# A change to a kernel

A Trainium2 kernel in raw Bass. Each change is traced through the code before it is run; then its result is given, and at the end why.

## The inputs

The reference program's inputs, by name, type and shape:

~~~text
x: float32 [64, 32, 128]
ctx_1024: float32 [64, 257, 128]
L0_xattn_wq: float32 [128, 1024]
L0_xattn_wk: float32 [128, 1024]
L0_xattn_wv: float32 [128, 1024]
L0_xattn_wo: float32 [1024, 128]
L0_xattn_bo: float32 [128]
L0_xattn_w1: float32 [128, 512]
L0_xattn_b1: float32 [512]
L0_xattn_w2: float32 [512, 128]
L0_xattn_b2: float32 [128]
L0_xattn_ln1_g: float32 [128]
L0_xattn_ln1_b: float32 [128]
L0_xattn_ln2_g: float32 [128]
L0_xattn_ln2_b: float32 [128]
L0_attn_Wq: float32 [8, 16, 128, 64]
L0_attn_bq: float32 [8, 16, 64]
L0_attn_Wk: float32 [8, 16, 128, 64]
L0_attn_bk: float32 [8, 16, 64]
L0_attn_Wv: float32 [8, 16, 128, 64]
L0_attn_bv: float32 [8, 16, 64]
L0_attn_Wo: float32 [8, 1024, 128]
L0_attn_bo: float32 [8, 128]
L0_attn_ln1_s: float32 [8, 128]
L0_attn_ln1_b: float32 [8, 128]
L0_attn_W1: float32 [8, 128, 512]
L0_attn_b1: float32 [8, 512]
L0_attn_W2: float32 [8, 512, 128]
L0_attn_b2: float32 [8, 128]
L0_attn_ln2_s: float32 [8, 128]
L0_attn_ln2_b: float32 [8, 128]
L0_ffn_w_gate: float32 [512, 128]
L0_ffn_w_up: float32 [512, 128]
L0_ffn_w_down: float32 [128, 512]
L1_xattn_Wq: float32 [128, 128]
L1_xattn_Wk: float32 [128, 128]
L1_xattn_Wv: float32 [128, 128]
L1_xattn_Wp: float32 [128, 128]
L1_xattn_focusing_factor: float32 []
L1_attn_Wq: float32 [128, 128]
L1_attn_Wk: float32 [128, 128]
L1_attn_Wv: float32 [128, 128]
L1_ffn_router_w: float32 [128, 8]
L1_ffn_gate_proj: float32 [8, 128, 352]
L1_ffn_up_proj: float32 [8, 128, 352]
L1_ffn_down_proj: float32 [8, 352, 128]
~~~

## The kernel

This version passes the check below. Parts that the changes do not touch are left out, as marked.

~~~python
from contextlib import ExitStack, contextmanager
import numpy as np
import concourse.bass as bass
from concourse import mybir
P = 128
B, S, D = 64, 32, 128
TOK = B * S
HALF = TOK // 2
BANK = 512
F32 = mybir.dt.float32
BF16 = mybir.dt.bfloat16
F32R = mybir.dt.float32r
# ... lines 13 to 15 left out
LAYERS = 8
HK = 16 * 64
CH = HK // P
FF = 512
FCH = FF // P
C_QKV, C_WO, C_W1, C_W2 = 0, 3 * HK, 3 * HK + CH * D, 3 * HK + CH * D + FF
WCOLS = C_W2 + FCH * D
C_BQ, C_BK, C_BV, C_BO, C_S1, C_B1, C_BF1, C_BF2, C_S2, C_B2 = 0, 8, 16, 24, 25, 26, 27, 31, 32, 33
# ... lines 24 to 35 left out
def wait_past(eng, sem, value):
    if isinstance(value, int) and value <= 0:
        return
    eng.wait_ge(sem, value)
def wait_ahead(eng, sem, value):
    if isinstance(value, int) and value <= 0:
        return
    eng.wait_ge(sem, value + 1)
# ... lines 44 to 54 left out
def layernorm_all(nc, sems, ones, eps, src, dst, psum, tmp, loads=None):
    mean_ready, centred, squared, var_ready, rstd_ready, chain, done = sems
    parts = TOK // BANK
    def of(p):
        return slice(p * BANK, (p + 1) * BANK)
# ... lines 60 to 63 left out
    with nc.Block() as block:
# ... lines 65 to 69 left out
        def _(pe):
            def mean(p):
                nc.tensor.matmul(mean_of(p), ones[:, :], src[:, of(p)], start=True, stop=True).then_inc(mean_ready, 1)
            def var(p):
                pe.wait_ge(squared, p + 1)
                nc.tensor.matmul(var_of(p), ones[:, :], tmp[:, of(p)], start=True, stop=True).then_inc(var_ready, 1)
            for p in range(3):
                mean(p)
            var(0)
            mean(3)
            for p in range(1, parts):
                var(p)
        @block.scalar
        def _(act):
            nc.scalar.preload_act_table_set(LOG_EXP)
            for p in range(parts):
                act.wait_ge(var_ready, p + 1)
                nc.scalar.activation(tmp[:, of(p)], var_of(p), ACT.Ln, bias=eps).then_inc(chain, 1)
                act.wait_ge(chain, p + 1)
                nc.scalar.activation(tmp[:, of(p)], tmp[:, of(p)], ACT.Exp, scale=-0.5).then_inc(rstd_ready, 1)
        @block.gpsimd
        def _(pool):
            for p in range(parts):
# ... lines 93 to 95 left out
        def _(dve):
            def normalise(p):
                dve.wait_ge(rstd_ready, p + 1)
                nc.vector.tensor_tensor(dst[:, of(p)], dst[:, of(p)], tmp[:, of(p)], ALU.mult).then_inc(done, 1)
            for p in range(parts):
                dve.wait_ge(mean_ready, p + 1)
                nc.vector.tensor_tensor(dst[:, of(p)], src[:, of(p)], mean_of(p), ALU.subtract).then_inc(centred, 1)
            for p in range(parts):
                normalise(p)
def l0_attention(nc, x_in, consts, layers_dram):
    with ExitStack() as ctx:
        def sb(name, shape, dt=F32):
            return ctx.enter_context(nc.sbuf_tensor("a_" + name, shape, dt))
        sem = ctx.enter_context(semaphores(nc, "a_"))
        ones, eps5, eps6 = consts["mean"], consts["eps5"], consts["eps6"]
        tile_q, tile_k, tile_v, tile_t = (ctx.enter_context(nc.psum_tensor(f"a_ps{i}", [P, HALF], F32))
# ... lines 112 to 114 left out
        att = sb("att", [P, 2, CH, HALF])
# ... lines 116 to 119 left out
        den = sb("den", [P, 2, HALF])
        num = sb("num", [P, 2, HALF])
# ... lines 122 to 124 left out
        z = sb("z", [P, HALF])
        x1 = sb("x1", [P, HALF])
        hid = sb("hid", [P, FCH, HALF])
        w_loaded = [sem("w_loaded0"), sem("w_loaded1")]
        def first_layers(sp):
            for par in range(2):
                sp.dma_start(w[:, par, :], layers_dram[par]).then_inc(w_loaded[par], 16)
        ln_sems = [sem(n) for n in ("ln_mean", "ln_centred", "ln_squared", "ln_var", "ln_rstd", "ln_chain", "ln_normed")]
        layernorm_all(nc, ln_sems, ones, eps5, x_in, x,
                      [tile_q, tile_k, tile_v, tile_t], att[:, 0, 0:2, :].rearrange("p a b -> p (a b)"), first_layers)
        q_ready, k_ready, v_ready = sem("q_ready"), sem("k_ready"), sem("v_ready")
        q_parts, k_parts = sem("q_parts"), sem("k_parts")
        q_elu, q_feat, k_feat = sem("q_elu"), sem("q_feat"), sem("k_feat")
        kv_prod, k_summed, kv_summed = sem("kv_prod"), sem("k_summed"), sem("kv_summed")
        d_ready, n_ready = sem("d_ready"), sem("n_ready")
        d_log, d_inv, att_done = sem("d_log"), sem("d_inv"), sem("att_done")
        wo_done, w2_done = sem("wo_done"), sem("w2_done")
        gelu_done, hid_ready, hid_gelu = sem("gelu_done"), sem("hid_ready"), sem("hid_gelu")
        z_added, mean_done, z_centred = sem("z_added"), sem("mean_done"), sem("z_centred")
# ... lines 144 to 149 stand in the diff
            return w[:, par, C_BIAS + c:C_BIAS + c + 1]
        def bank(ap, j):
            return ap[:, j * BANK:(j + 1) * BANK]
        def all_windows(eng, window, tail_alone):
            window(0, 0, 0, False)
            with eng.Fori(0, (LAYERS - 2) // 2) as pair:
                for par in range(2):
                    window(4 * pair + 2 * par + 1, par, 1, True)
                    window(4 * pair + 2 * par + 2, 1 - par, 0, True)
            last = 2 * LAYERS - 3
# ... lines 160 to 166 stand in the diff
                with sp.Fori(0, (LAYERS - 2) // 2) as pair:
                    for par in range(2):
                        wait_ahead(sp, affine, 8 * pair + 4 * par + 4)
# ... lines 170 to 176 stand in the diff
                    for j in range(2):
                        t0 = half * HALF + j * BANK
# ... lines 179 to 194 stand in the diff
                    for j in range(2):
                        last = nc.tensor.matmul(bank(tile_t, j), ones[:, :], bank(z, j), start=True, stop=True)
                    last.then_inc(mean_done, 1)
                def var(k):
                    pe.wait_ge(z_squared, k + 1)
                    for j in range(2):
# ... lines 201 to 211 stand in the diff
                        last = nc.tensor.matmul(bank(tile, j), col(par, C_W1 + c * P, P), bank(x1, j), start=True, stop=True)
                    last.then_inc(hid_ready, 1)
                def ffn_down(v, par, j):
                    pe.wait_ge(hid_gelu, 4 * v + 4)
                    for c in range(FCH):
                        last = nc.tensor.matmul(bank(tile_t, j), col(par, C_W2 + c * D, D),
                                                bank(hid[:, c, :], j), start=(c == 0), stop=(c == FCH - 1))
# ... lines 219 to 267 stand in the diff
            @block.scalar
# ... lines 269 to 288 stand in the diff
                    wait_ahead(act, normed, 2 * v)
                    wait_ahead(act, wo_done, v + 1)
                    nc.scalar.activation(g[:, :], tile_t[:, :], ACT.Gelu_apprx_tanh, bias=bias(par, C_BO)).then_inc(gelu_done, 1)
                    log_exp_again()
                def log_exp_again():
                    nc.scalar.preload_act_table_set(LOG_EXP)
                def square(k):
                    act.wait_ge(z_centred, k + 1)
                    nc.scalar.activation(g[:, :], z[:, :], ACT.Square).then_inc(z_squared, 1)
                def rsqrt(k):
                    act.wait_ge(var_done, k + 1)
                    nc.scalar.activation(g[:, :], tile_t[:, :], ACT.Ln, bias=eps6).then_inc(var_log, 1)
                    wait_ahead(act, var_log, k + 1)
# ... lines 302 to 308 stand in the diff
                    log_exp_again()
                def gelu_down(v, par):
                    wait_ahead(act, normed, 2 * v + 1)
                    wait_ahead(act, w2_done, v + 1)
# ... lines 313 to 433 stand in the diff
                    pool.wait_ge(kv_summed, n + 1)
                    nc.gpsimd.tensor_tensor(by_batch(num[:, b, :]), by_batch(qf[:, b, :]),
                                            bcast(kvsum[:, b, :], S), ALU.mult).then_inc(n_ready, 1)
                unit(0, 0)
                unit(1, 1)
                with pool.Fori(1, CH * LAYERS) as pair:
                    for b in range(2):
                        unit(2 * pair + b, b)
TILES = TOK // P
ROUND = 1.5 * 2.0 ** 23
def l0_ffn(nc, x_in, consts, dram):
    with ExitStack() as ctx:
        def sb(name, shape, dt=F32):
            return ctx.enter_context(nc.sbuf_tensor("f_" + name, shape, dt))
        sem = ctx.enter_context(semaphores(nc, "f_"))
        ones, ident, eps5 = consts["mean"], consts["ident"], consts["eps5"]
        banks = [ctx.enter_context(nc.psum_tensor(f"f_ps{i}", [P, HALF], F32)) for i in range(4)]
        xn = sb("xn", [P, TOK])
# ... lines 452 to 455 left out
        layernorm_all(nc, ln_sems, ones, eps5, x_in, xn, banks, tmp,
# ... lines 457 to 467 left out
        scale = sb("scale", [P, TILES])
# ... lines 469 to 481 left out
        with nc.Block() as block:
            @block.tensor
            def _(pe):
# ... lines 485 to 488 left out
                nc.tensor.matmul(banks[2][:, 0:3], ones, wsum[:, :], start=True, stop=True).then_inc(wsum_read, 1)
# ... lines 490 to 500 left out
            def _(dve):
# ... lines 502 to 508 left out
                c.done(nc.vector.reciprocal(scale[:, :], amax[:, :]))
                c.done(nc.vector.tensor_scalar(scale[:, :], scale[:, :], 127.0, None, ALU.mult))
                c.done(nc.vector.reciprocal(back[:, :], scale[:, :]))
                xr = tmp[:, :].rearrange("p (t c) -> p t c", c=P)
                for i in range(2):
                    c.done(nc.vector.tensor_tensor(xr[:, 8 * i:8 * i + 8, :], wide(i),
                                                   bcast(scale[:, 8 * i:8 * i + 8], P), ALU.mult))
# ... lines 516 to 536 left out
        with nc.Block() as block:
            @block.tensor
            def _(pe):
# ... lines 540 to 546 left out
                with pe.Fori(0, TILES // 2) as i:
                    for b in range(2):
                        pe.wait_ge(h_quant, 2 * i + (b + 1))
                        turned = banks[2][:, b * FF:(b + 1) * FF].bitcast(BF16)
                        for c in range(FCH):
                            last = nc.tensor.transpose(turned[:, c * P:(c + 1) * P], hq[:, b, c * P:(c + 1) * P], identb[:, :])
                        last.then_inc(h_turned, 1)
                    for b in range(2):
                        pe.wait_ge(h_kept, 2 * i + (b + 1))
                        pe.wait_ge(y_free, 2 * i + (b + 1))
                        for c in range(FCH):
                            last = nc.tensor.matmul(banks[3][:, b * BANK:b * BANK + P], hqt[:, b, c * P:(c + 1) * P],
                                                    wt[:, 2, c * P:(c + 1) * P], start=(c == 0), stop=(c == FCH - 1))
# ... lines 560 to 565 left out
            def _(act):
                with act.Fori(0, TILES // 2) as i:
                    for b in range(2):
# ... lines 569 to 571 left out
                        nc.scalar.activation(gate[:, b, :], banks[b][:, 0:FF], ACT.Silu,
                                             scale=gback[:, bass.ds(t, 1)]).then_inc(gated, 1)
# ... lines 574 to 581 left out
            def _(dve):
# ... lines 583 to 601 left out
                with dve.Fori(0, TILES // 2) as i:
                    for b in range(2):
                        t = 2 * i + b
                        ht = h[:, bass.ds(t, 1), :].rearrange("p t c -> p (t c)")
                        nc.vector.tensor_scalar(hr[:, b, :], ht, scale[:, bass.ds(t, 1)], ROUND, ALU.mult, ALU.add).then_inc(h_rounded, 1)
# ... lines 607 to 620 left out
def pack_ffn(a):
    down = a["L0_ffn_w_down"].T.reshape(FCH, P, D).transpose(1, 0, 2).reshape(P, 1, FF)
    return {"ffnw": np.ascontiguousarray(np.concatenate(
        [a["L0_ffn_w_gate"].T.reshape(P, 1, FF), a["L0_ffn_w_up"].T.reshape(P, 1, FF), down], axis=1))}
EXPERTS = 8
# ... lines 626 to 637 left out
def l1_moe(nc, x_in, consts, dram):
    with ExitStack() as ctx:
        def sb(name, shape, dt=F32):
            return ctx.enter_context(nc.sbuf_tensor("m_" + name, shape, dt))
        sem = ctx.enter_context(semaphores(nc, "m_"))
        ones, ident, eps5 = consts["mean"], consts["ident"], consts["eps5"]
# ... lines 644 to 656 left out
        layernorm_all(nc, ln_sems, ones, eps5, x_in, xn, banks, tmp, first_loads)
# ... lines 658 to 669 left out
        hid = sb("hid", [P, 2, 3, HALF])
# ... lines 671 to 678 left out
        with nc.Block() as block:
# ... lines 680 to 692 left out
            def _(act):
                act.wait_ge(shifted, 1)
                nc.scalar.activation(prob[:, :, :], prob[:, :, :], ACT.Exp).then_inc(exped, 1)
# ... lines 696 to 700 left out
            def _(dve):
# ... lines 702 to 705 left out
                nc.vector.tensor_tensor(prob[:, :, :], sc, bcast(red[:, :], EXPERTS), ALU.subtract).then_inc(shifted, 1)
# ... lines 707 to 717 left out
        def bank(ap, j):
            return ap[:, j * BANK:(j + 1) * BANK]
# ... lines 720 to 730 left out
        with nc.Block() as block:
# ... lines 732 to 739 left out
            def _(pe):
# ... lines 741 to 774 left out
                def down(k, par, half):
                    pe.wait_ge(hid_lo_done, 3 * k + 3)
                    wait_ahead(pe, added, k)
                    for j in range(2):
                        for c, (f0, fn) in enumerate(ECH):
                            last = product(bank(tile_o, j), weights(par, E_DOWN + c * D, D, fn),
                                           (hid_hi[0:fn, half, c, :], hid_lo[0:fn, half, c, :]),
                                           slice(j * BANK, (j + 1) * BANK), start=(c == 0), stop=(c == 2))
                    last.then_inc(down_done, 1)
# ... lines 784 to 788 left out
            def _(act):
# ... lines 790 to 792 left out
                def hid_high(k, half, c):
                    fn = ECH[c][1]
                    act.wait_ge(hid_done, 3 * k + (c + 1))
                    nc.scalar.activation(hid_hi[0:fn, half, c, :], hid[0:fn, half, c, :], ACT.Copy).then_inc(hid_hi_done, 1)
# ... lines 797 to 837 left out
            def _(dve):
# ... lines 839 to 857 left out
                def down(k, par, half):
                    wait_ahead(dve, down_done, k + 1)
                    t = slice(half * HALF, (half + 1) * HALF)
                    nc.vector.tensor_tensor(x_in[:, t], x_in[:, t], tile_o[:, :], ALU.add).then_inc(added, 1)
# ... lines 862 to 869 left out
def pack_moe(a):
    down = np.zeros((EXPERTS, 3 * P, D), np.float32)
    down[:, :EF] = a["L1_ffn_down_proj"]
    down = down.reshape(EXPERTS, 3, P, D).transpose(0, 2, 1, 3).reshape(EXPERTS, P, 3 * D)
# ... lines 874 to 886 left out
def l1_attention(nc, x_in, consts, dram):
    with ExitStack() as ctx:
        def sb(name, shape, dt=F32):
            return ctx.enter_context(nc.sbuf_tensor("t_" + name, shape, dt))
        sem = ctx.enter_context(semaphores(nc, "t_"))
        ones, eps5 = consts["mean"], consts["eps5"]
# ... lines 893 to 897 left out
        with ExitStack() as inner:
            def sbi(name, shape, dt=F32):
                return inner.enter_context(nc.sbuf_tensor("t_" + name, shape, dt))
# ... lines 901 to 1114 left out
CT = 2
# ... lines 1116 to 1129 left out
def q_phase(nc, sem, x_in, consts, dram, w, w_loaded, vec, q_res, qn, wvo, wk_hi, wk_lo):
    with ExitStack() as inner:
        def sbi(name, shape, dt=F32):
            return inner.enter_context(nc.sbuf_tensor("x_" + name, shape, dt))
        ones, ident, eps5, back8 = consts["mean"], consts["ident"], consts["eps5"], consts["ln256"]
# ... lines 1135 to 1170 left out
        with nc.Block() as block:
# ... lines 1172 to 1261 left out
            def _(act):
                nc.scalar.preload_act_table_set(LOG_EXP)
                def square(t):
                    act.wait_ge(q_ready, t + 1)
                    wait_past(act, ss_ready, t - 1)
                    nc.scalar.activation(sq[:, t % 2, :], q_ps[t % 2][:, :], ACT.Square).then_inc(q_squared, 1)
                def rsqrt(t):
                    act.wait_ge(ss_kept, t + 1)
                    nc.scalar.activation(rq[:, t % 2, :], rq[:, t % 2, :], ACT.Ln, scale=NORM_SCALE).then_inc(ss_log, 1)
                    act.wait_ge(ss_log, t + 1)
                    nc.scalar.activation(rq[:, t % 2, :], rq[:, t % 2, :], ACT.Exp, scale=-0.5, bias=back8).then_inc(rq_done, 1)
# ... lines 1273 to 1319 left out
            def _(dve):
                def norm(t):
                    dve.wait_ge(q_squared, t + 1)
                    wait_past(dve, q_scaled, t - 1)
                    nc.vector.tensor_reduce(rq[:, t % 2, :], sq[:, t % 2, :].rearrange("p (h d) -> p h d", d=XDH), AX_X,
                                            ALU.add).then_inc(ss_ready, 1)
                    dve.wait_ge(ss_ready, t + 1)
                    nc.vector.tensor_scalar(rq[:, t % 2, :], rq[:, t % 2, :], NORM2_MIN, None, ALU.max).then_inc(ss_kept, 1)
                def scale(t):
# ... lines 1329 to 1380 left out
def context_loop(nc, sem, consts, dram, w, vec, q_res, qn, wvo, wk_hi, wk_lo):
    with ExitStack() as inner:
        def sbi(name, shape, dt=F32):
            return inner.enter_context(nc.sbuf_tensor("x_" + name, shape, dt))
        def bank_of(name):
            return inner.enter_context(nc.psum_tensor("x_b_" + name, [P, BANK], F32))
# ... lines 1387 to 1393 left out
        stats, mv, rstd = sbi("stats", [P, 2 * CT, 6]), sbi("mv", [P, 2 * CT, 2]), sbi("rstd", [P, 2 * CT])
# ... lines 1395 to 1425 left out
        with nc.Block() as block:
# ... lines 1427 to 1523 left out
            def _(act):
# ... lines 1525 to 1534 left out
                def square(b, c):
                    n = KCH * b + c
                    act.wait_ge(k_ready, n + 1)
                    wait_past(act, n_summed, n - 1)
                    nc.scalar.activation(sqk[:, n % 2, :], b_k[n % 2][:, :], ACT.Square).then_inc(k_squared, 1)
# ... lines 1540 to 1582 left out
            def _(dve):
# ... lines 1584 to 1603 left out
                def norm(b, c):
                    n = KCH * b + c
                    dve.wait_ge(k_squared, n + 1)
                    nc.vector.tensor_reduce(rn[:, b % 4, 8 * c:8 * c + 8], sqk[:, n % 2, :].rearrange("p (h d) -> p h d", d=XDH),
                                            AX_X, ALU.add).then_inc(n_summed, 1)
                    if c == KCH - 1:
                        dve.wait_ge(n_summed, n + 1)
                        nc.vector.tensor_scalar(rn[:, b % 4, :], rn[:, b % 4, :], NORM2_MIN, None, ALU.max).then_inc(n_kept, 1)
# ... lines 1612 to 1663 left out
def l0_xattn(nc, x_in, consts, dram):
    with ExitStack() as ctx:
        def sb(name, shape, dt=F32):
            return ctx.enter_context(nc.sbuf_tensor("x_" + name, shape, dt))
        sem = ctx.enter_context(semaphores(nc, "x_"))
        ones, ident, eps5, back8 = consts["mean"], consts["ident"], consts["eps5"], consts["ln256"]
# ... lines 1670 to 1704 left out
                    def up(t, c):
                        n = 4 * t + c
                        pe.wait_ge(xm_ready, t + 1)
                        wait_past(pe, h_gelu, n - 3)
                        nc.tensor.matmul(h_ps[c][:, :], wm[:, X_W1 + c * P:X_W1 + (c + 1) * P], xm[:, of(t)],
                                         start=True, stop=True).then_inc(h_ready, 1)
                    def down(t, c):
                        pe.wait_ge(h_gelu, 4 * t + c + 1)
                        wait_past(pe, o_added, t - 1)
                        ins = nc.tensor.matmul(o_ps[t % 2][:, :], wm[:, X_W2 + c * P:X_W2 + (c + 1) * P], hid[:, t % 2, c, :],
                                               start=(c == 0), stop=(c == 3))
                        if c == 3:
                            ins.then_inc(o_ready, 1)
# ... lines 1718 to 1744 left out
    col = lambda v: v.reshape(-1, P).T
# ... lines 1746 to 1766 left out
        ones, ident, eps5, eps6 = consts["mean"], consts["ident"], consts["eps5"], consts["eps6"]
# ... lines 1768 to 1784 left out
        scale = sb("scale", [P, UT])
# ... lines 1786 to 2130 left out
    x_in = dram("x_t", a["x"].reshape(TOK, D).T)
# ... lines 2132 to 2138 left out
~~~

## The check

Each version is built for the chip and then run in the instruction-level simulator with its race detector on. The run must end, and the outputs must be finite and agree with the reference within bounds. A version can fail by a data race, a semaphore race, a deadlock, NaN or inf, wrong values, a read of memory that it has not written, or a refusal by the build. The simulator fills memory that was never written with NaN and refuses most reads of bytes that still belong to an earlier tile. The race detector takes semaphore waits and drains, with what follows from them, as order. Queue order serves between TensorE's matmuls and transposes, except in the row-tile case below; on another engine it does not order a compute instruction's write after an earlier compute instruction's read, whatever the distance. It also counts as data races, when nothing orders them, two engines on one PSUM bank and 32-partition quadrant, reads included; two matmuls from different row tiles of one tiling mode into one bank and quadrant; and two Pool instructions in which different Q7 cores both read or both write the same 16 partitions, the cores being counted from each operand's start partition. A wait on an engine's compute instruction covers its earlier compute instructions. Most reads of SBUF or PSUM bytes last written under another tensor's name are refused, padding included.

## Change 1, to the kernel above

~~~diff
--- before.py
+++ after.py
@@ -144,6 +144,8 @@
         z_squared, var_done, var_log = sem("z_squared"), sem("var_done"), sem("var_log")
         rstd, normed, affine = sem("rstd"), sem("normed"), sem("affine")
         res_done = sem("res_done")
+        UP_TILES = (tile_t, tile_k, tile_q, tile_t)
+        LAST_UP_TILES = (tile_t, tile_k, tile_q, tile_v)
         def col(par, c, n=1):
             return w[:, par, c:c + n]
         def bias(par, c):
@@ -160,7 +162,7 @@
             window(last, 0, 1, True)
             window(last + 1, 1, 0, True)
             window(last + 2, 1, 1, True)
-            tail_alone(last + 2, 1, 1)
+            tail_alone(last + 2, 1)
         with nc.Block() as block:
             @block.sync
             def _(sp):
@@ -170,7 +172,7 @@
                         sp.dma_start(w[:, par, :], layers_dram[bass.ds(2 * pair + (par + 2), 1)].rearrange("a p c -> (a p) c")).then_inc(w_loaded[par], 16)
             @block.tensor
             def _(pe):
-                def project(n, v, par, half, u, part):
+                def project(n, par, half, u, part):
                     tile, free, ready = ((tile_q, q_parts, q_ready), (tile_k, k_parts, k_ready),
                                          (tile_v, kv_prod, v_ready))[part]
                     wait_past(pe, free, n)
@@ -179,16 +181,15 @@
                         last = nc.tensor.matmul(bank(tile, j), col(par, part * HK + u * P, P),
                                                 x[:, t0:t0 + BANK], start=True, stop=True)
                     last.then_inc(ready, 1)
-                def project_out(v, par, half, c0, c1):
-                    if c0 % 4 == 0:
-                        pe.wait_ge(att_done, 8 * v + (c0 + 4))
+                def project_out(v, par, half, c0):
+                    pe.wait_ge(att_done, 8 * v + (c0 + 2))
                     if c0 == 0:
                         wait_ahead(pe, var_log, 2 * v)
-                    for c in range(c0, c1):
+                    for c in range(c0, c0 + 2):
                         for j in range(2):
                             last = nc.tensor.matmul(bank(tile_t, j), col(par, C_WO + c * D, D),
                                                     bank(att[:, half, c, :], j), start=(c == 0), stop=(c == CH - 1))
-                    if c1 == CH:
+                    if c0 + 2 == CH:
                         last.then_inc(wo_done, 1)
                 def mean(k):
                     pe.wait_ge(z_added, k + 1)
@@ -201,11 +202,11 @@
                         last = nc.tensor.matmul(bank(tile_t, j), ones[:, :], bank(g, j), start=True, stop=True)
                     last.then_inc(var_done, 1)
                 def ffn_up(v, par, n, c):
-                    tile = (tile_t, tile_q, tile_k, tile_t)[c]
+                    tile = UP_TILES[c]
                     if c == 0:
                         wait_ahead(pe, affine, 2 * v + 1)
                     elif c < 3:
-                        pe.wait_ge((q_parts, k_parts)[c - 1], n + 1)
+                        pe.wait_ge((k_parts, q_parts)[c - 1], n + 1)
                     else:
                         pe.wait_ge(hid_gelu, 4 * v + 1)
                     for j in range(2):
@@ -219,49 +220,113 @@
                     if j:
                         last.then_inc(w2_done, 1)
                 def window(v, par, half, tail):
-                    tp = par if half else 1 - par
+                    tv, tp, th = v - 1, par if half else 1 - par, 1 - half
+                    def q_of(u):
+                        project(8 * v + u, par, half, u, 0)
+                    def k_of(u):
+                        project(8 * v + u, par, half, u, 1)
+                    def v_of(u):
+                        project(8 * v + u, par, half, u, 2)
+                    def out(c0):
+                        if tail:
+                            project_out(tv, tp, th, c0)
+                    def up(c):
+                        if tail:
+                            ffn_up(tv, tp, 8 * v + 4, c)
+                    def down(j):
+                        if tail:
+                            ffn_down(tv, tp, j)
+                    def norm(op, i):
+                        if tail:
+                            op(2 * tv + i)
+                    out(0)
+                    out(2)
                     if not half:
                         pe.wait_ge(w_loaded[par], 4 * v - 8 * par + 16)
                     wait_ahead(pe, affine, 2 * v - 2)
-                    for u in range(CH):
-                        n = 8 * v + u
-                        if tail and u == 5:
-                            pe.wait_ge(hid_gelu, 4 * v - 2)
-                        project(n, v, par, half, u, 0)
-                        if tail and u == 5:
-                            pe.wait_ge(hid_gelu, 4 * v - 1)
-                        project(n, v, par, half, u, 1)
-                        if tail and u == 6:
-                            mean(2 * v - 1)
-                        if tail and u < 2:
-                            project_out(v - 1, tp, 1 - half, 4 * u, 4 * u + 2)
-                        if tail and u == 5:
-                            ffn_down(v - 1, tp, 0)
-                        project(n, v, par, half, u, 2)
-                        if tail and u < 2:
-                            project_out(v - 1, tp, 1 - half, 4 * u + 2, 4 * u + 4)
-                        if tail and u == 2:
-                            mean(2 * v - 2)
-                        if tail and u == 3:
-                            var(2 * v - 2)
-                        if tail and u == 4:
-                            for c in range(FCH):
-                                ffn_up(v - 1, tp, n, c)
-                        if tail and u == 5:
-                            ffn_down(v - 1, tp, 1)
-                        if tail and u == 6:
-                            var(2 * v - 1)
-                def tail_alone(v, par, half):
-                    for c in range(0, CH, 4):
-                        project_out(v, par, half, c, c + 4)
-                    mean(2 * v)
-                    var(2 * v)
-                    for c in range(FCH):
-                        ffn_up(v, par, 8 * v + 7, c)
-                    for j in range(2):
-                        ffn_down(v, par, j)
-                    mean(2 * v + 1)
-                    var(2 * v + 1)
+                    k_of(0)
+                    q_of(0)
+                    out(4)
+                    q_of(1)
+                    v_of(0)
+                    k_of(1)
+                    out(6)
+                    k_of(2)
+                    q_of(2)
+                    norm(mean, 0)
+                    v_of(1)
+                    k_of(3)
+                    v_of(2)
+                    norm(var, 0)
+                    q_of(3)
+                    k_of(4)
+                    v_of(3)
+                    q_of(4)
+                    up(0)
+                    up(1)
+                    v_of(4)
+                    up(2)
+                    up(3)
+                    if tail:
+                        pe.wait_ge(hid_gelu, 4 * tv + 2)
+                    k_of(5)
+                    if tail:
+                        pe.wait_ge(hid_gelu, 4 * tv + 3)
+                    q_of(5)
+                    down(0)
+                    k_of(6)
+                    down(1)
+                    v_of(5)
+                    q_of(6)
+                    norm(mean, 1)
+                    v_of(6)
+                    k_of(7)
+                    norm(var, 1)
+                    q_of(7)
+                    v_of(7)
+                def tail_alone(v, par):
+                    def out(c, j):
+                        last = nc.tensor.matmul(bank(tile_t, j), col(par, C_WO + c * D, D), bank(att[:, 1, c, :], j),
+                                                start=(c == 0), stop=(c == CH - 1))
+                        if c == CH - 1:
+                            last.then_inc(wo_done, 1)
+                    def mean_part(i, j):
+                        pe.wait_ge(z_added, 2 * v + 2 * i + j + 1)
+                        nc.tensor.matmul(bank(tile_t, j), ones[:, :], bank(z, j), start=True, stop=True).then_inc(mean_done, 1)
+                    def var_part(i, j):
+                        pe.wait_ge(z_squared, 2 * v + 2 * i + j + 1)
+                        nc.tensor.matmul(bank(tile_t, j), ones[:, :], bank(g, j), start=True, stop=True).then_inc(var_done, 1)
+                    def up_part(j):
+                        wait_ahead(pe, affine, 2 * v + j + 1)
+                        for c in range(FCH):
+                            nc.tensor.matmul(bank(LAST_UP_TILES[c], j), col(par, C_W1 + c * P, P), bank(x1, j),
+                                             start=True, stop=True).then_inc(hid_ready, 1)
+                    def down_part(j):
+                        for c in range(FCH):
+                            pe.wait_ge(hid_gelu, 4 * v + 4 * j + c + 1)
+                            last = nc.tensor.matmul(bank(tile_t, j), col(par, C_W2 + c * D, D), bank(hid[:, c, :], j),
+                                                    start=(c == 0), stop=(c == FCH - 1))
+                        last.then_inc(w2_done, 1)
+                    wait_ahead(pe, var_log, 2 * v)
+                    for c in range(CH):
+                        pe.wait_ge(att_done, 8 * v + c + 1)
+                        for j in range(2):
+                            out(c, j)
+                    for j in range(2):
+                        mean_part(0, j)
+                    for j in range(2):
+                        var_part(0, j)
+                    pe.wait_ge(k_parts, 8 * v + 8)
+                    pe.wait_ge(q_parts, 8 * v + 8)
+                    pe.wait_ge(kv_prod, 8 * v + 8)
+                    for j in range(2):
+                        up_part(j)
+                    for j in range(2):
+                        down_part(j)
+                    for j in range(2):
+                        mean_part(1, j)
+                    for j in range(2):
+                        var_part(1, j)
                 for sem_ahead in (wo_done, w2_done):
                     pe.sem_inc(sem_ahead, 1)
                 all_windows(pe, window, tail_alone)
@@ -269,20 +334,19 @@
             def _(act):
                 def q_part(n, par, u):
                     b = u % 2
-                    wait_past(act, kv_summed, n - 1)
                     wait_past(act, n_ready, n - 1)
                     act.wait_ge(q_ready, n + 1)
                     nc.scalar.activation(eq[:, b, :], tile_q[:, :], ACT.Exp, bias=bias(par, C_BQ + u))
                     nc.scalar.activation(qf[:, b, :], tile_q[:, :], ACT.Relu, bias=bias(par, C_BQ + u)).then_inc(q_parts, 1)
                 def k_part(n, par, u):
                     b = u % 2
+                    wait_past(act, kv_summed, n - 1)
                     act.wait_ge(k_ready, n + 1)
                     nc.scalar.activation(ek[:, b, :], tile_k[:, :], ACT.Exp, bias=bias(par, C_BK + u))
                     nc.scalar.activation(kf[:, b, :], tile_k[:, :], ACT.Relu, bias=bias(par, C_BK + u)).then_inc(k_parts, 1)
-                def log_den(n, b):
+                def invert_den(n, b):
                     act.wait_ge(d_ready, n + 1)
                     nc.scalar.activation(den[:, b, :], den[:, b, :], ACT.Ln, bias=eps6).then_inc(d_log, 1)
-                def invert_den(n, b):
                     act.wait_ge(d_log, n + 1)
                     nc.scalar.activation(den[:, b, :], den[:, b, :], ACT.Exp, scale=-1.0).then_inc(d_inv, 1)
                 def gelu_out(v, par):
@@ -302,7 +366,7 @@
                     nc.scalar.activation(g[:, :], g[:, :], ACT.Exp, scale=-0.5).then_inc(rstd, 1)
                 def gelu_hidden(v, par):
                     wait_ahead(act, w2_done, v)
-                    for c, tile in enumerate((tile_t, tile_q, tile_k, tile_t)):
+                    for c, tile in enumerate(UP_TILES):
                         act.wait_ge(hid_ready, 4 * v + c + 1)
                         nc.scalar.activation(hid[:, c, :], tile[:, :], ACT.Gelu_apprx_tanh,
                                              bias=bias(par, C_BF1 + c)).then_inc(hid_gelu, 1)
@@ -313,121 +377,257 @@
                     nc.scalar.activation(g[:, :], tile_t[:, :], ACT.Gelu_apprx_tanh, bias=bias(par, C_BF2)).then_inc(gelu_done, 1)
                     log_exp_again()
                 def window(v, par, half, tail):
-                    tp = par if half else 1 - par
-                    for u in range(CH):
-                        n = 8 * v + u
-                        if tail and u == 7:
-                            rsqrt(2 * v - 1)
-                        q_part(n, par, u)
-                        if tail and u == 3:
-                            square(2 * v - 2)
-                        k_part(n, par, u)
-                        if tail and u == 6:
-                            square(2 * v - 1)
-                        if tail or u:
-                            log_den(n - 1, 1 - u % 2)
-                            invert_den(n - 1, 1 - u % 2)
-                        if tail and u == 1:
-                            gelu_out(v - 1, tp)
-                        if tail and u == 3:
-                            rsqrt(2 * v - 2)
-                        if tail and u == 4:
-                            gelu_hidden(v - 1, tp)
-                        if tail and u == 5:
-                            gelu_down(v - 1, tp)
-                def tail_alone(v, par, half):
-                    log_den(8 * v + 7, 1)
+                    tv, tp = v - 1, par if half else 1 - par
+                    def q_of(u):
+                        q_part(8 * v + u, par, u)
+                    def k_of(u):
+                        k_part(8 * v + u, par, u)
+                    def inverse(u):
+                        if tail or u >= 0:
+                            invert_den(8 * v + u, u % 2)
+                    def of_tail(op, *args):
+                        if tail:
+                            op(*args)
+                    k_of(0)
+                    q_of(0)
+                    inverse(-1)
+                    q_of(1)
+                    k_of(1)
+                    of_tail(gelu_out, tv, tp)
+                    k_of(2)
+                    q_of(2)
+                    inverse(0)
+                    of_tail(square, 2 * tv)
+                    k_of(3)
+                    of_tail(rsqrt, 2 * tv)
+                    q_of(3)
+                    k_of(4)
+                    inverse(1)
+                    q_of(4)
+                    of_tail(gelu_hidden, tv, tp)
+                    k_of(5)
+                    inverse(2)
+                    q_of(5)
+                    k_of(6)
+                    of_tail(gelu_down, tv, tp)
+                    inverse(3)
+                    q_of(6)
+                    of_tail(square, 2 * tv + 1)
+                    inverse(4)
+                    of_tail(rsqrt, 2 * tv + 1)
+                    k_of(7)
+                    inverse(5)
+                    q_of(7)
+                    inverse(6)
+                def tail_alone(v, par):
+                    def square_part(i, j):
+                        act.wait_ge(z_centred, 2 * v + 2 * i + j + 1)
+                        nc.scalar.activation(bank(g, j), bank(z, j), ACT.Square).then_inc(z_squared, 1)
+                    def rsqrt_part(i, j):
+                        k = 2 * v + 2 * i + j
+                        act.wait_ge(var_done, k + 1)
+                        nc.scalar.activation(bank(g, j), bank(tile_t, j), ACT.Ln, bias=eps6).then_inc(var_log, 1)
+                        wait_ahead(act, var_log, k + 1)
+                        nc.scalar.activation(bank(g, j), bank(g, j), ACT.Exp, scale=-0.5).then_inc(rstd, 1)
+                    def gelu_out_part(j):
+                        wait_ahead(act, wo_done, v + 1 + j)
+                        nc.scalar.activation(bank(g, j), bank(tile_t, j), ACT.Gelu_apprx_tanh,
+                                             bias=bias(par, C_BO)).then_inc(gelu_done, 1)
+                    def gelu_hidden_part(j):
+                        for c in range(FCH):
+                            act.wait_ge(hid_ready, 4 * v + 4 * j + c + 1)
+                            nc.scalar.activation(bank(hid[:, c, :], j), bank(LAST_UP_TILES[c], j), ACT.Gelu_apprx_tanh,
+                                                 bias=bias(par, C_BF1 + c)).then_inc(hid_gelu, 1)
+                    def gelu_down_part(j):
+                        wait_ahead(act, normed, 2 * v + 1 + j)
+                        wait_ahead(act, w2_done, v + 1 + j)
+                        nc.scalar.activation(bank(g, j), bank(tile_t, j), ACT.Gelu_apprx_tanh,
+                                             bias=bias(par, C_BF2)).then_inc(gelu_done, 1)
                     invert_den(8 * v + 7, 1)
-                    gelu_out(v, par)
-                    square(2 * v)
-                    rsqrt(2 * v)
-                    gelu_hidden(v, par)
-                    gelu_down(v, par)
-                    square(2 * v + 1)
-                    rsqrt(2 * v + 1)
+                    wait_ahead(act, normed, 2 * v)
+                    for j in range(2):
+                        gelu_out_part(j)
+                    log_exp_again()
+                    for j in range(2):
+                        square_part(0, j)
+                    for j in range(2):
+                        rsqrt_part(0, j)
+                    wait_ahead(act, w2_done, v)
+                    for j in range(2):
+                        gelu_hidden_part(j)
+                    for j in range(2):
+                        gelu_down_part(j)
+                    log_exp_again()
+                    for j in range(2):
+                        square_part(1, j)
+                    for j in range(2):
+                        rsqrt_part(1, j)
                 act.sem_inc(var_log, 1)
                 log_exp_again()
                 all_windows(act, window, tail_alone)
             @block.vector
             def _(dve):
-                def q_feature(n, b):
+                def clip_q(n, b):
                     dve.wait_ge(q_parts, n + 1)
                     nc.vector.tensor_scalar(eq[:, b, :], eq[:, b, :], 1.0, -1.0, ALU.min, ALU.add).then_inc(q_elu, 1)
+                def feature_q(n, b):
                     dve.wait_ge(q_elu, n + 1)
                     nc.vector.scalar_tensor_tensor(out=qf[:, b, :], in0=eq[:, b, :], scalar=1.0, in1=qf[:, b, :],
                                                    op0=ALU.add, op1=ALU.add).then_inc(q_feat, 1)
-                def kv_sums(n, par, u):
-                    b = u % 2
+                def feature_k(n, b):
                     dve.wait_ge(k_parts, n + 1)
                     nc.vector.scalar_tensor_tensor(out=kf[:, b, :], in0=ek[:, b, :], scalar=1.0, in1=kf[:, b, :],
                                                    op0=ALU.min, op1=ALU.add).then_inc(k_feat, 1)
+                def sum_k(n, b):
                     dve.wait_ge(k_feat, n + 1)
-                    wait_past(dve, n_ready, n - 1)
+                    wait_past(dve, d_ready, n - 1)
                     nc.vector.tensor_reduce(ksum[:, b, :], by_batch(kf[:, b, :]), AX_X, ALU.add).then_inc(k_summed, 1)
+                def product_kv(n, par, u):
+                    b = u % 2
+                    dve.wait_ge(k_feat, n + 1)
                     dve.wait_ge(v_ready, n + 1)
                     nc.vector.scalar_tensor_tensor(out=ek[:, b, :], in0=tile_v[:, :], scalar=bias(par, C_BV + u),
                                                    in1=kf[:, b, :], op0=ALU.add, op1=ALU.mult).then_inc(kv_prod, 1)
+                def sum_kv(n, b):
                     dve.wait_ge(kv_prod, n + 1)
+                    wait_past(dve, n_ready, n - 1)
                     nc.vector.tensor_reduce(kvsum[:, b, :], by_batch(ek[:, b, :]), AX_X, ALU.add).then_inc(kv_summed, 1)
                 def attend(n, b, half, c, v):
                     dve.wait_ge(d_inv, n + 1)
                     dve.wait_ge(n_ready, n + 1)
                     if c == 0:
                         wait_ahead(dve, wo_done, v - 1)
-                    nc.vector.tensor_tensor(att[:, half, c, :], num[:, b, :], den[:, b, :], ALU.mult).then_inc(att_done, 1)
-                def add_residual(k, resid):
+                    nc.vector.scalar_tensor_tensor(out=att[:, half, c, :], in0=num[:, b, :], scalar=1.0, in1=den[:, b, :],
+                                                   op0=ALU.mult, op1=ALU.mult).then_inc(att_done, 1)
+                def add_residual(k, resid, z_read, part=slice(0, HALF)):
                     dve.wait_ge(gelu_done, k + 1)
-                    wait_ahead(dve, affine, k)
-                    nc.vector.tensor_tensor(z[:, :], g[:, :], resid, ALU.add).then_inc(z_added, 1)
-                def centre(k):
+                    wait_ahead(dve, affine, z_read)
+                    nc.vector.scalar_tensor_tensor(out=z[:, part], in0=g[:, part], scalar=1.0, in1=resid,
+                                                   op0=ALU.mult, op1=ALU.add).then_inc(z_added, 1)
+                def centre(k, part=slice(0, HALF)):
                     dve.wait_ge(mean_done, k + 1)
-                    nc.vector.tensor_tensor(z[:, :], z[:, :], tile_t[:, :], ALU.subtract).then_inc(z_centred, 1)
-                def normalise(k, out, scale, shift):
+                    nc.vector.tensor_tensor(z[:, part], z[:, part], tile_t[:, part], ALU.subtract).then_inc(z_centred, 1)
+                def normalise(k, out, scale, shift, part=slice(0, HALF)):
                     dve.wait_ge(rstd, k + 1)
-                    nc.vector.tensor_tensor(z[:, :], z[:, :], g[:, :], ALU.mult).then_inc(normed, 1)
+                    nc.vector.scalar_tensor_tensor(out=z[:, part], in0=z[:, part], scalar=1.0, in1=g[:, part],
+                                                   op0=ALU.mult, op1=ALU.mult).then_inc(normed, 1)
                     wait_ahead(dve, normed, k + 1)
-                    nc.vector.tensor_scalar(out, z[:, :], scale, shift, ALU.mult, ALU.add).then_inc(affine, 1)
+                    nc.vector.tensor_scalar(out, z[:, part], scale, shift, ALU.mult, ALU.add).then_inc(affine, 1)
                 def x_of(half):
                     return x[:, half * HALF:(half + 1) * HALF]
                 def window(v, par, half, tail):
-                    tp = par if half else 1 - par
-                    for u in range(CH):
-                        n = 8 * v + u
-                        if tail and u == 7:
-                            normalise(2 * v - 1, x_of(1 - half), bias(tp, C_S2), bias(tp, C_B2))
-                        q_feature(n, u % 2)
-                        if tail and u == 2:
-                            add_residual(2 * v - 2, x_of(1 - half))
-                        if tail and u == 6:
-                            centre(2 * v - 1)
-                        kv_sums(n, par, u)
-                        if tail and u == 2:
-                            centre(2 * v - 2)
-                        if tail and u == 3:
-                            normalise(2 * v - 2, x1[:, :], bias(tp, C_S1), bias(tp, C_B1))
-                        if u:
-                            attend(n - 1, 1 - u % 2, half, u - 1, v)
-                        elif tail:
-                            attend(n - 1, 1, 1 - half, CH - 1, v - 1)
-                        if tail and u == 5:
-                            add_residual(2 * v - 1, x1[:, :])
-                def tail_alone(v, par, half):
-                    attend(8 * v + 7, 1, half, CH - 1, v)
-                    add_residual(2 * v, x_of(half))
-                    centre(2 * v)
-                    normalise(2 * v, x1[:, :], bias(par, C_S1), bias(par, C_B1))
-                    add_residual(2 * v + 1, x1[:, :])
-                    centre(2 * v + 1)
-                    normalise(2 * v + 1, x_of(half), bias(par, C_S2), bias(par, C_B2))
+                    tv, tp, th = v - 1, par if half else 1 - par, 1 - half
+                    def sums_k(u):
+                        sum_k(8 * v + u, u % 2)
+                    def sums_kv(u):
+                        sum_kv(8 * v + u, u % 2)
+                    def features_k(u):
+                        feature_k(8 * v + u, u % 2)
+                    def products_kv(u):
+                        product_kv(8 * v + u, par, u)
+                    def clips_q(u):
+                        clip_q(8 * v + u, u % 2)
+                    def features_q(u):
+                        feature_q(8 * v + u, u % 2)
+                    def attends(u):
+                        attend(8 * v + u, u % 2, half, u, v)
+                    features_k(0)
+                    sums_k(0)
+                    clips_q(0)
+                    if tail:
+                        attend(8 * v - 1, 1, th, CH - 1, tv)
+                    products_kv(0)
+                    clips_q(1)
+                    sums_kv(0)
+                    features_q(0)
+                    features_k(1)
+                    features_q(1)
+                    if tail:
+                        add_residual(2 * tv, x_of(th), 2 * tv)
+                    sums_k(1)
+                    features_k(2)
+                    if tail:
+                        centre(2 * tv)
+                    products_kv(1)
+                    sums_kv(1)
+                    attends(0)
+                    products_kv(2)
+                    sums_k(2)
+                    clips_q(2)
+                    features_q(2)
+                    sums_kv(2)
+                    if tail:
+                        normalise(2 * tv, x1[:, :], bias(tp, C_S1), bias(tp, C_B1))
+                    features_k(3)
+                    products_kv(3)
+                    clips_q(3)
+                    sums_k(3)
+                    features_q(3)
+                    features_k(4)
+                    attends(1)
+                    sums_kv(3)
+                    sums_k(4)
+                    products_kv(4)
+                    sums_kv(4)
+                    features_k(5)
+                    clips_q(4)
+                    sums_k(5)
+                    features_q(4)
+                    attends(2)
+                    clips_q(5)
+                    features_q(5)
+                    features_k(6)
+                    if tail:
+                        add_residual(2 * tv + 1, x1[:, :], 2 * tv + 1)
+                    products_kv(5)
+                    sums_k(6)
+                    if tail:
+                        centre(2 * tv + 1)
+                    attends(3)
+                    clips_q(6)
+                    sums_kv(5)
+                    products_kv(6)
+                    attends(4)
+                    features_q(6)
+                    if tail:
+                        normalise(2 * tv + 1, x_of(th), bias(tp, C_S2), bias(tp, C_B2))
+                    sums_kv(6)
+                    features_k(7)
+                    attends(5)
+                    sums_k(7)
+                    clips_q(7)
+                    products_kv(7)
+                    features_q(7)
+                    attends(6)
+                    sums_kv(7)
+                def tail_alone(v, par):
+                    parts = [slice(j * BANK, (j + 1) * BANK) for j in range(2)]
+                    def x_part(j):
+                        return slice(HALF + j * BANK, HALF + (j + 1) * BANK)
+                    attend(8 * v + 7, 1, 1, CH - 1, v)
+                    for j in range(2):
+                        add_residual(2 * v + j, x[:, x_part(j)], 2 * v, parts[j])
+                    for j in range(2):
+                        centre(2 * v + j, parts[j])
+                    nc.vector.tensor_tensor(x_in[:, 0:HALF], x_in[:, 0:HALF], x[:, 0:HALF], ALU.add).then_inc(res_done, 1)
+                    for j in range(2):
+                        normalise(2 * v + j, x1[:, parts[j]], bias(par, C_S1), bias(par, C_B1), parts[j])
+                    for j in range(2):
+                        add_residual(2 * v + 2 + j, x1[:, parts[j]], 2 * v + 1 + j, parts[j])
+                    for j in range(2):
+                        centre(2 * v + 2 + j, parts[j])
+                    for j in range(2):
+                        normalise(2 * v + 2 + j, x[:, x_part(j)], bias(par, C_S2), bias(par, C_B2), parts[j])
+                        wait_ahead(dve, affine, 2 * v + 3 + j)
+                        nc.vector.tensor_tensor(x_in[:, x_part(j)], x_in[:, x_part(j)], x[:, x_part(j)], ALU.add).then_inc(res_done, 1)
                 for sem_ahead in (normed, affine):
                     dve.sem_inc(sem_ahead, 1)
                 all_windows(dve, window, tail_alone)
-                wait_ahead(dve, affine, 4 * LAYERS)
-                nc.vector.tensor_tensor(x_in[:, :], x_in[:, :], x[:, :], ALU.add).then_inc(res_done, 1)
             @block.gpsimd
             def _(pool):
                 def unit(n, b):
                     pool.wait_ge(k_summed, n + 1)
+                    pool.wait_ge(q_feat, n + 1)
                     wait_past(pool, att_done, n - 1)
                     nc.gpsimd.tensor_tensor(by_batch(den[:, b, :]), by_batch(qf[:, b, :]),
                                             bcast(ksum[:, b, :], S), ALU.mult).then_inc(d_ready, 1)
~~~

### Trace

1. The hunks in order.
- New tuples `UP_TILES` (t, k, q, t) and `LAST_UP_TILES` (t, k, q, v). `tail_alone` loses its half argument.
- `project` drops an unused argument. `project_out` takes two chunks and waits `att_done` per pair. `ffn_up` swaps tile_q and tile_k along with the semaphores.
- The PE window is a new list, and the PE tail works by PSUM bank.
- Act: the `kv_summed` wait moves from `q_part` to `k_part`; the Ln and Exp of den merge; the window is a new list; the tail works by bank.
- DVE: features and sums split into six helpers, with `sum_k` guarded by `d_ready` and `sum_kv` by `n_ready`; some `tensor_tensor` become `scalar_tensor_tensor`; the window and tail are new; the residual into `x_in` splits in two.
- Pool: `unit` gains a wait on `q_feat`.

2. Does every helper run once per unit, in order, so that counts mean what the waits assume? In the DVE list, `features_k`, `sums_k`, `products_kv`, `sums_kv`, `clips_q` and `features_q` each appear 0 to 7 ascending. `attends` runs 0 to 6, with number 7 as `attend(8 * v - 1, ...)` in the next window. PE has K, Q and V 0 to 7 each; Act has k and q 0 to 7 and inverse -1 to 6. Units 0 to 127 fill `LAYERS * 16`, and `tail_alone` adds attend 127 and inverse 127. The counts agree.

3. Is `eq`/`qf` still protected without `kv_summed` in `q_part`? It waits `n_ready` ≥ n-1, so unit n-2 has finished both reads of `qf`. Unit n-2 itself did `pool.wait_ge(q_feat, n + 1)`, and `feature_q` is the last reader of `eq`. The new Pool wait is therefore needed, and it closes this.

4. `ek`/`kf`: `k_part` waits `kv_summed` ≥ n-1, that is `sum_kv(n-2)`. `sum_k(n-2)` also reads `kf`; in the list `sums_k(u)` always precedes `sums_kv(u)`, for instance `sums_k(5)` long before `sums_kv(5)`. A wait covers earlier instructions of that engine. `product_kv` overwrites `ek` only after `k_feat` ≥ n+1, when `feature_k` has read it. No hazard remains here.

5. `ksum[b]` is read by Pool's den product n-2: `d_ready` ≥ n-1 covers it. `kvsum[b]` is read by the num product: `n_ready` ≥ n-1. `den`/`num` are rewritten after `att_done` ≥ n-1, which is attend n-2. `att` half is reused under `wo_done` ≥ v, that is tails 0 to v-2.

6. PSUM in the window, v=5, tv=4. `out(0)` waits `var_log` ≥ 9, so the eight earlier Ln reads of tile_t are done. `mean` follows `z_added`, after the Gelu read; `var` follows `z_squared`, after the centre read. `up(0)` waits `affine` ≥ 10. `up(1)` writes tile_k after `k_parts` ≥ 45 (k_part 44 done); `up(2)` writes tile_q after `q_parts` ≥ 45. `up(3)` rewrites tile_t after `hid_gelu` ≥ 17. `k_of(5)` waits `hid_gelu` ≥ 18 (c=1, tile_k) and `q_of(5)` ≥ 19 (c=2, tile_q), matching the swapped tuple. `down` waits 20. The Trainium skill's PSUM page says that two engines on one bank and quadrant collide even at different addresses; each pair here is ordered.

7. Weights: `out(0)` and `out(2)` now stand before the `w_loaded` wait. At half 0 they use `1 - par`, the previous layer, loaded already. v=14 waits 56-8+16 = 64, four loads of par 1. The sync engine reloads par 0 at `affine` ≥ 5, after four normalisations, which includes the last `C_B2` read. Projection waits `affine` ≥ 2v-1, so tails 0 to v-2 have written x.

8. Can the four lists deadlock? Run a steady window with unit numbers relative to 8v.
- K0, Q0, inverse(-1) need only the old window's sums; attend(-1) follows, then `out(6)` passes. `k_of(2)` on Act needs `sums_kv(0)`, which DVE issues before `add_residual`. `centre` needs mean, after K2 and Q2; these need parts 1 only.
- `products_kv(2)` needs V2, behind K3, which needs k_part 2: issued. `normalise` needs var, after V2; Act reaches rsqrt after k 3, needing `sums_kv(1)`: earlier on DVE.
- `products_kv(4)` needs V4, behind `up(1)`, which needs k_part 4, needing `sums_kv(2)`: earlier. q 4 needs unit 2, needing attend 0, `features_q(2)` and `sums_kv(2)`: earlier.
- `features_k(6)` needs K6, behind `down(0)`, all four hidden Gelus; k 6 needs `sums_kv(4)`, before `features_k(5)`. q 5 needs unit 3, with attend 1 and `sums_kv(3)` earlier.
- `sums_k(6)` needs `d_ready` of unit 4, with `features_q(4)` and attend 2 earlier. `centre` 1 needs Q6, needing q 5. `attends(4)` needs inverse 4, after the second square, which needs only centre. The second normalise needs K7, needing k 6. `attends(6)` needs unit 6, with `features_q(6)`, `sums_kv(6)` and attend 4 earlier. `sums_kv(7)` then needs unit 5 only. The cycle search finds none.

9. The lone tail, v=15. Entry values: `z_added`, `mean_done`, `z_squared`, `var_done`, `rstd`, `gelu_done` 30; `var_log`, `normed`, `affine` 31; `wo_done`, `w2_done` 16; `hid_ready`, `hid_gelu` 60.
- Each bank's last output matmul raises `wo_done` to 17, 18; Act waits 17, 18. `add_residual` 30+j waits `gelu_done` 31+j; `mean_part` waits `z_added` 31+j; `rsqrt_part` waits `var_log` 32+j; `normalise` waits `normed` 32+j. All are the increments just before.
- `up_part(j)` waits `affine` 32+j, after all three tile semaphores ≥ 128, so tile_v is also free. `hid_ready` becomes 61 to 68. `down_part(j)` waits 60+4j+c+1, and its c=0 wait covers the Gelu read of tile_t bank j.
- `gelu_down_part` waits `normed` 32+j and `w2_done` 17+j. The second `add_residual` waits `affine` 32+j, covering z and x1. `mean_part(1, j)` waits 33+j; `var_log` then 34+j.

10. Is the early residual ordered? x half 0 was written by normalise 29; both `add_residual` calls before it waited `affine` ≥ 31, thirty increments past the initial one. The two last adds wait `affine` 34+j directly after their normalise. The DVE page of the Trainium skill warns that same-engine read-after-write needs a wait; these supply it. `res_done` now reaches 3, and no waiter appears within this block.

11. New operands: the `scalar_tensor_tensor` forms have two SBUF inputs from partition 0 and immediate 1.0, equal in value to the old multiply or add. `centre` still takes one PSUM input. No buffer is added or resized.

12. Every suspicion closed. The riskiest new access is the Act overwrite of `eq`/`qf` without the `kv_summed` wait, closed by `pool.wait_ge(q_feat, n + 1)` ahead of `n_ready`. The forecast is that the version passes, with the residual risk in the hand-written order of the lists.

Verdict before the run: it passes the check (chance of passing: 88 in 100).

### Result

The version passed the check. It also gave the right result on a Trainium2 chip.

## Why change 1 passed

A near version deadlocked:

~~~text
DeadlockException: Deadlock detected!
simulate(): machine quiescent with 31 timeline(s) still parked — deadlock:
  core 0 I-10681: parked on SemWait { wait: SyncWait { sync_type: semaphore, id: 134, ant_name: Some("a_z_centred"), wait_mode: sem_ge_imm, wait_value: Some(31), wait_reg: None }, receive_overhead_ns: 8 }
  core 0 I-12147: parked on SemWait { wait: SyncWait { sync_type: semaphore, id: 140, ant_name: Some("a_affine"), wait_mode: sem_ge_imm, wait_value: Some(32), wait_reg: None }, receive_overhead_ns: 7 }
[cut]
~~~

From that version to this one:

~~~diff
--- before.py
+++ after.py
@@ -500,7 +500,7 @@
                     nc.vector.scalar_tensor_tensor(out=att[:, half, c, :], in0=num[:, b, :], scalar=1.0, in1=den[:, b, :],
                                                    op0=ALU.mult, op1=ALU.mult).then_inc(att_done, 1)
-                def add_residual(k, resid, part=slice(0, HALF)):
+                def add_residual(k, resid, z_read, part=slice(0, HALF)):
                     dve.wait_ge(gelu_done, k + 1)
-                    wait_ahead(dve, affine, k)
+                    wait_ahead(dve, affine, z_read)
                     nc.vector.scalar_tensor_tensor(out=z[:, part], in0=g[:, part], scalar=1.0, in1=resid,
                                                    op0=ALU.mult, op1=ALU.add).then_inc(z_added, 1)
@@ -544,5 +544,5 @@
                     features_q(1)
                     if tail:
-                        add_residual(2 * tv, x_of(th))
+                        add_residual(2 * tv, x_of(th), 2 * tv)
                     sums_k(1)
                     features_k(2)
@@ -579,5 +579,5 @@
                     features_k(6)
                     if tail:
-                        add_residual(2 * tv + 1, x1[:, :])
+                        add_residual(2 * tv + 1, x1[:, :], 2 * tv + 1)
                     products_kv(5)
                     sums_k(6)
@@ -607,5 +607,5 @@
                     attend(8 * v + 7, 1, 1, CH - 1, v)
                     for j in range(2):
-                        add_residual(2 * v + j, x[:, x_part(j)], parts[j])
+                        add_residual(2 * v + j, x[:, x_part(j)], 2 * v, parts[j])
                     for j in range(2):
                         centre(2 * v + j, parts[j])
@@ -614,5 +614,5 @@
                         normalise(2 * v + j, x1[:, parts[j]], bias(par, C_S1), bias(par, C_B1), parts[j])
                     for j in range(2):
-                        add_residual(2 * v + 2 + j, x1[:, parts[j]], parts[j])
+                        add_residual(2 * v + 2 + j, x1[:, parts[j]], 2 * v + 1 + j, parts[j])
                     for j in range(2):
                         centre(2 * v + 2 + j, parts[j])
~~~

The rule comes from the code: DVE issues in order, so a wait there on `affine` can count only increments that its own earlier instructions make. The lone tail splits each normalisation by bank, so a step's index no longer equals the number of normalisations before it.

At v = 15, `affine` enters at 31: one `dve.sem_inc` plus 30 normalisations. Both first residual adds stand before any tail `normalise`, and both now take `z_read` = `2 * v`, so `wait_ahead(dve, affine, z_read)` asks for 31. The near version's `wait_ahead(dve, affine, k)` used k = 31 for j = 1 and asked for 32, which only the `normalise` behind it on the same queue raises.

The message fits: I-12147 is parked on `a_affine` at 32, very likely that add. I-10681 on `a_z_centred` at 31 is very likely `square_part(0, 0)`, starved because `centre` stands behind the add.

The second pair passes `2 * v + 1 + j`, asking for 32 and 33, exactly the two increments that release z and x1 bank by bank. The near version asked for 33 and 34 there; 34 was likewise out of reach, though that point was not run.

The trace in hindsight. Steps 9 and 10 decided the tail: entry value 31, `affine` ≥ 31 for both first adds, 32+j for the second pair. They show the waits can be met, though step 8's explicit cycle search covered only the steady window, and step 12 named `eq`/`qf` as the riskiest access, not this self-wait.

Step 1 is false in "the residual into `x_in` splits in two": the code issues three adds, one over `0:HALF` and one per bank, as step 10's `res_done` of 3 agrees.

The pass settles, for the simulator, the residual doubt about the hand-written order of the lists.

To carry over. When a loop tail is split into parts, recount each wait that used the step index as a count, above all a wait on a semaphore that only the same engine raises: its target must be reached by instructions ahead of it in that queue.
